# A change to a kernel

A Trainium2 kernel in raw Bass. Each change is traced through the code before it is run; then its result is given, and at the end why.

## The inputs

From the reference program:

~~~python
kernel_name = 'mk_adaln_d1_jaxref_r8_82b8c5'
_drawn_inputs = setup_inputs
def setup_inputs(seed: int=0):
    np.random.seed(seed)
    _w = jnp.asarray
    def _L0_attn_setup():
        import jax, jax.numpy as jnp
        import numpy as np
        NUM_HEADS = 16
        HEAD_DIM = 64
        NEG_INF = -1000000000.0
        def rotary_embedding(x, seq_len, head_dim):
            positions = jnp.arange(seq_len)
            dim_pairs = jnp.arange(0, head_dim, 2)
            freqs = 1.0 / 10000.0 ** (dim_pairs / head_dim)
            angles = positions[:, None] * freqs[None, :]
            cos = jnp.cos(angles)[:, None, :]
            sin = jnp.sin(angles)[:, None, :]
            x1 = x[..., ::2]
            x2 = x[..., 1::2]
            out1 = x1 * cos - x2 * sin
            out2 = x1 * sin + x2 * cos
            return jnp.stack([out1, out2], axis=-1).reshape(x.shape)
        key = jax.random.key(seed)
        k1, k2, k3 = jax.random.split(key, 3)
        batch, seq_len, embed_dim = (2, 256, 128)
        x = jax.random.normal(k1, (batch, seq_len, embed_dim), dtype=jnp.float32)
        W_qkv = jax.random.normal(k2, (embed_dim, 3 * NUM_HEADS * HEAD_DIM), dtype=jnp.float32) * 0.02
        W_out = jax.random.normal(k3, (NUM_HEADS * HEAD_DIM, embed_dim), dtype=jnp.float32) * 0.02
        return {'x': x, 'W_qkv': W_qkv, 'W_out': W_out}
    _L0_attn_in = _L0_attn_setup()
    def _L0_ffn_setup():
        import jax, jax.numpy as jnp
        import numpy as np
        B, S, H, E, K, I = (4, 256, 128, 8, 2, 512)
        GATE_EPS = 1e-06
        LN_EPS = 1e-05
        key = jax.random.key(seed)
        k0, k1, k2, k3 = jax.random.split(key, 4)
        x = jax.random.normal(k0, (B, S, H), jnp.float32)
        gate_w = jax.random.normal(k1, (E, H), jnp.float32) * np.float32(np.sqrt(2.0 / (H + E)))
        expert_bias = jnp.zeros((E,), jnp.float32)
        w_up = jax.random.normal(k2, (E, I, H), jnp.float32) * np.float32(np.sqrt(2.0 / (H + I)))
        w_down = jax.random.normal(k3, (E, H, I), jnp.float32) * np.float32(np.sqrt(2.0 / (H + I)))
        return {'x': x, 'gate_w': gate_w, 'expert_bias': expert_bias, 'w_up': w_up, 'w_down': w_down}
    _L0_ffn_in = _L0_ffn_setup()
    _L0_c = _w((lambda *s: np.random.randn(*s).astype(np.float32) * 0.05)(8, 128))
    _L0_wmod = _w((lambda *s: np.random.randn(*s).astype(np.float32) * 0.05)(128, 6 * 128) * 128 ** (-0.5))
    _d = {'L0_attn_x': _L0_attn_in['x'], 'L0_attn_W_qkv': _L0_attn_in['W_qkv'], 'L0_attn_W_out': _L0_attn_in['W_out'], 'L0_ffn_gate_w': _L0_ffn_in['gate_w'], 'L0_ffn_expert_bias': _L0_ffn_in['expert_bias'], 'L0_ffn_w_up': _L0_ffn_in['w_up'], 'L0_ffn_w_down': _L0_ffn_in['w_down'], 'L0_c': _L0_c, 'L0_wmod': _L0_wmod}
    _x0 = _d['L0_attn_x']
    _d['L0_attn_x'] = jax.random.normal(jax.random.fold_in(jax.random.key(seed), 1), (8, 512, 128), dtype=_x0.dtype)
    del _x0
    return _d
def setup_inputs(seed=0):
    import zlib
    import numpy as np
    out = dict(_drawn_inputs(seed))
    spreads = {'L0_ffn_expert_bias': (0.0, 0.1)}
    factors = {'L0_attn_W_qkv': 5.764, 'L0_attn_W_out': 6.161}
    for name, (base, spread) in spreads.items():
        noise = np.random.default_rng([zlib.crc32(name.encode()), seed]).standard_normal(out[name].shape)
        drawn = base * np.exp(spread * noise) if base else spread * noise
        out[name] = jnp.asarray(drawn.astype(out[name].dtype))
    for name, factor in factors.items():
        out[name] = (out[name] * factor).astype(out[name].dtype)
    return out
~~~

## The kernel

This version passes the check below. Parts that the changes do not touch are left out, as marked.

~~~python
from contextlib import ExitStack
import concourse.bass as bass
from concourse import mybir
F32 = mybir.dt.float32
F32R = mybir.dt.float32r
BF16 = mybir.dt.bfloat16
ACT = mybir.ActivationFunctionType
ALU = mybir.AluOpType
AX = mybir.AxisListType
P = 128
B, S, E = 8, 512, 128
NT = B * S // P
TB = S // P
NH, HD = 16, 64
HP = NH // 2
STEPS = B * HP
NX, I = 8, 512
IC = I // P
NQ = NT // 4
GROUPS = ((0, NQ), (NQ, NT))
WH = NX * I // 2
GATE_EPS, LN_EPS = 1e-6, 1e-5
# ... lines 23 to 25 left out
def wait(engine, semaphore, value):
    if not isinstance(value, int) or value > 0:
        engine.wait_ge(semaphore, value)
def in_pairs(engine, count, body):
    body(0, 0)
    body(1, 1)
    with engine.Fori(1, count // 2) as i:
        body(2 * i, 0)
        body(2 * i + 1, 1)
def adaln_kernel(nc, x_in, w_qkv, w_out, gate_w, expert_bias, w_up, w_down, c_t, w_mod,
                 cos_in, sin_in, ident_in, mask_in, rank_in, out):
    ctx = ExitStack()
    with ctx:
        def sem(name):
            return ctx.enter_context(nc.semaphore(name))
        def sb(scope, name, shape, dt=F32):
            return scope.enter_context(nc.sbuf_tensor(name, shape, dt))
        ps = ctx.enter_context(nc.psum_tensor("ps", [P, 8, 512], F32))
        x_all = sb(ctx, "x_all", [P, NT, E])
        h_hi = sb(ctx, "h_hi", [P, NT * P], F32R)
        h_lo = sb(ctx, "h_lo", [P, NT * P], F32R)
        rows4 = sb(ctx, "rows4", [B, 4, E])
        ident = sb(ctx, "ident", [P, P])
# ... lines 49 to 56 stand in the diff
            sem(n) for n in ("d_x0", "d_x1", "d_x2", "d_x3", "d_late", "d_e0", "d_e1", "d_e2", "d_e3"))
        d_x, d_e = (d_x0, d_x1, d_x2, d_x3), (d_e0, d_e1, d_e2, d_e3)
        def chain(engine, done, base=0):
            count = [base]
            def step(*instructions):
                for ins in instructions:
                    ins.then_inc(done, 1)
                    count[0] = count[0] + 1
                wait(engine, done, count[0])
            return step
        NORM_STEPS = 14
        HALF, OVER_E, EPS, MINUS_HALF, ONE_AND_HALF = range(5)
        NUMBERS = (0.5, 1.0 / E, LN_EPS, -0.5, 1.5)
        def norm_factors(step, e, st, mean_, rstd_, t):
            t0, t1, t2 = t
            def k(i):
                return numbers[:, i, 0:t0.shape[-1]]
            step(e.tensor_tensor(t0, st(1), st(4), op=ALU.subtract),
                 e.tensor_tensor(t1, st(1), st(4), op=ALU.add),
                 e.tensor_tensor(t2, st(2), st(5), op=ALU.add))
            step(e.tensor_tensor(t0, t0, k(HALF), op=ALU.mult),
                 e.tensor_tensor(mean_, t1, k(HALF), op=ALU.mult),
                 e.tensor_tensor(t2, t2, k(OVER_E), op=ALU.mult))
            step(e.tensor_tensor(t0, t0, t0, op=ALU.mult),
                 e.tensor_tensor(t2, t2, k(EPS), op=ALU.add))
            step(e.tensor_tensor(t1, t0, t2, op=ALU.add))
            step(e.tensor_tensor(t2, t1, k(MINUS_HALF), op=ALU.pow))
            step(e.tensor_tensor(t0, t2, t2, op=ALU.mult))
            step(e.tensor_tensor(t0, t0, t1, op=ALU.mult))
# ... lines 86 to 98 stand in the diff
                                      mean[:, bass.ds(b * TB + t, 1)], rstd[:, bass.ds(b * TB + t, 1)],
                                      ALU.subtract, ALU.mult)
            return ins
        att = ctx.enter_context(ExitStack())
        wq_hi = sb(att, "wq_hi", [P, HP * 384], F32R)
        wq_lo = sb(att, "wq_lo", [P, HP * 384], F32R)
        wo = sb(att, "wo", [P, HP * E])
        ga = sb(att, "ga", [P, B, E])
        cos = sb(att, "cos", [P, TB, 256])
        sin = sb(att, "sin", [P, TB, 256])
        ident_b = sb(att, "ident_b", [P, P], BF16)
        mask_b = sb(att, "mask_b", [P, P], BF16)
        with ExitStack() as ph:
            wq_f = sb(ph, "wq_f", [P, HP * 384])
            mask_f = sb(ph, "mask_f", [P, P])
            ct = sb(ph, "ct", [P, 3, B])
            wm = sb(ph, "wm", [P, 6 * E])
            mod1 = sb(ph, "mod1", [P, 2, B])
# ... lines 117 to 126 stand in the diff
                @block.sync
                def _(e):
                    e.dma_start(ct[:, 0, :], c_t).then_inc(d_c, 16)
                    xv = x_in.rearrange("(n p) f -> p n f", p=P)
                    for q in range(4):
                        e.dma_start(x_all[:, NQ * q:NQ * (q + 1), :], xv[:, NQ * q:NQ * (q + 1), :])\
                            .then_inc(d_x[q], 16)
                    e.dma_start(cos[:].rearrange("p t f -> p (t f)"), cos_in).then_inc(d_late, 16)
                    e.dma_start(sin[:].rearrange("p t f -> p (t f)"), sin_in).then_inc(d_late, 16)
                    e.dma_start(wo[:].rearrange("p (h f) -> p h f", h=HP),
                                w_out.rearrange("(h p) f -> p h f", p=P)).then_inc(d_late, 16)
                @block.scalar
                def _(e):
                    e.dma_start(wm[:], w_mod).then_inc(d_m, 16)
                    e.dma_start(ident[:], ident_in).then_inc(d_i, 16)
                    e.dma_start(wq_f[:], w_qkv).then_inc(d_w, 16)
# ... lines 143 to 154 stand in the diff
                        wait(e, s_lo, b - 1)
                        wait(e, s_pause, b)
                        e.copy(pause[:, 1:2], pause[:, 0:1]).then_inc(s_pause, 1)
                        e.activation(ht[:, par, :], ps[:, par, :], ACT.Identity, bias=shift,
                                     scale=scale).then_inc(s_ht, 1)
                    in_pairs(e, B, batch)
                @block.tensor
                def _(e):
                    wait(e, s_silu, 1)
                    wait(e, d_m, 16)
                    for i in range(2):
                        e.matmul(ps[:, 3, i * B:(i + 1) * B], wm[:, i * E:(i + 1) * E], ct[:, 1, :], start=True,
                                 stop=True).then_inc(s_mm, 1)
                    e.matmul(ps[0:B, 2, :], ct[:, 1, :], wm[:, 2 * E:], start=True, stop=True).then_inc(s_mm, 1)
                    wait(e, d_i, 16)
                    wait(e, s_rows, 1)
                    for b in range(B):
                        mm = e.matmul(ps[:, 4 + b // TB, b % TB * E:(b % TB + 1) * E],
                                      ident[0:B, b:b + 1].to_broadcast([B, P]), rows4[:, 0, :], start=True, stop=True)
                    mm.then_inc(s_gb, 1)
                    def batch(b, par):
                        wait(e, s_xh, b + 1)
                        wait(e, s_ht, b - 1)
                        for t in range(TB):
                            mm = e.transpose(ps[:, par, t * P:(t + 1) * P], xh[:, par, t, :], ident[:])
                        mm.then_inc(s_tr, 1)
                    in_pairs(e, B, batch)
                @block.vector
                def _(e):
                    step = chain(e, s_dve)
                    wait(e, s_exp, 1)
                    step(e.tensor_scalar(ct[:, 1, :], ct[:, 1, :], 1.0, None, ALU.add))
                    step(e.reciprocal(ct[:, 2, :], ct[:, 1, :]))
                    e.tensor_tensor(ct[:, 1, :], ct[:, 0, :], ct[:, 2, :], op=ALU.mult).then_inc(s_silu, 1)
                    def tile_stats(first, last):
                        for n in range(first, last):
                            if n % NQ == 0:
                                wait(e, d_x[n // NQ], 16)
                            e.bn_stats(stats[:, n, :], x_all[:, n, :]).then_inc(s_st, 1)
                    tile_stats(0, NT // 2)
                    wait(e, s_mm, 3)
                    e.tensor_copy(mod1[:, 0, :], ps[:, 3, 0:B]).then_inc(s_mod, 1)
                    e.tensor_scalar(mod1[:, 1, :], ps[:, 3, B:2 * B], 1.0, None, ALU.add).then_inc(s_mod, 1)
                    step(e.tensor_copy(rows4[:].rearrange("b k f -> b (k f)"), ps[0:B, 2, :]))
                    step(e.tensor_scalar(rows4[:, 2, :], rows4[:, 2, :], 1.0, None, ALU.add))
                    for m in (0, 3):
                        src = rows4[:, m, :]
                        step(e.tensor_scalar(gt[:, 0], src, 0.0, 2.0, ALU.is_ge, ALU.mult),
                             e.scalar_tensor_tensor(out=gt[:, 1], in0=src, scalar=-1.0, in1=src,
                                                    op0=ALU.mult, op1=ALU.max))
                        step(e.tensor_scalar(gt[:, 0], gt[:, 0], -1.0, None, ALU.add))
                        ins = e.scalar_tensor_tensor(out=src, in0=gt[:, 1], scalar=0.25, in1=gt[:, 0],
                                                     op0=ALU.max, op1=ALU.mult)
                        if m == 0:
# ... lines 209 to 215 stand in the diff
                        wait(e, s_hi, b + 1)
# ... lines 217 to 228 stand in the diff
                    step(e.tensor_copy(ident_b[:], ident[:]), e.tensor_copy(mask_b[:], mask_f[:]))
                @block.gpsimd
                def _(e):
                    for i, number in enumerate(NUMBERS):
# ... lines 233 to 240 stand in the diff
            hb = [[sb(ph, f"hb{p}{q}", [P, S], F32R) for q in "hl"] for p in range(2)]
            raw = [sb(ph, f"raw{p}", [P, TB, 384]) for p in range(2)]
            rot = sb(ph, "rot", [P, TB, 256])
            qk = sb(ph, "qk", [P, TB, 256])
            qt = [[sb(ph, f"qt{p}{q}", [P, S], F32R) for q in "hl"] for p in range(2)]
            kt = [[sb(ph, f"kt{p}{q}", [P, S], F32R) for q in "hl"] for p in range(2)]
            prob = sb(ph, "prob", [P, 4, S])
            probt = [sb(ph, f"probt{p}", [P, 2, TB, S]) for p in range(2)]
            nmax = sb(ph, "nmax", [P, 2, NU])
            den = sb(ph, "den", [P, 2, NU])
            rden = sb(ph, "rden", [P, NU])
            rrep = sb(ph, "rrep", [P, TB, 2, HD])
            ones = sb(ph, "ones", [P, NU])
            wog = sb(ph, "wog", [P, E])
            ot = sb(ph, "ot", [P, S])
            s_hb = [sem("b_hb0"), sem("b_hb1")]
            (p_prj, p_tr, p_s, p_pt, p_o, p_r, p_out, a_raw, a_hi, a_exp, a_pt, a_r,
             v_max, v_pt, v_cos, v_lo, v_rden, v_ot, v_acc, g_sin, g_rot, g_rep, g_one, g_wo) = (
                sem("b_" + n) for n in (
                    "prj", "tr", "s", "pt", "o", "r", "out", "araw", "ahi", "aexp", "apt",
# ... lines 261 to 269 left out
            def work_bank(k):
                return ps[:, k % 2, :]
            def pe_project(e, n, par, t):
# ... lines 273 to 281 left out
                hi, lo = (hb[nxt][q][:, t * P:(t + 1) * P] for q in range(2))
                e.matmul(o, hi, wq_hi[:, cols], start=True, stop=False)
                e.matmul(o, hi, wq_lo[:, cols], start=False, stop=False)
                e.matmul(o, lo, wq_hi[:, cols], start=False, stop=True).then_inc(p_prj, 1)
            def pe_turn(e, n, which):
# ... lines 287 to 289 left out
                for t in range(TB):
                    mm = e.transpose(work_bank(which)[:, t * P:(t + 1) * P],
                                     qk[:, t, which * P:(which + 1) * P], ident[:])
                mm.then_inc(p_tr, 1)
            def pe_scores(e, n, par, u):
# ... lines 295 to 300 left out
                o = ps[:, bank_s + u % 2, 0:w]
                rows = slice(j * HD, (j + 1) * HD)
                cols = slice(i * P, (i + 1) * P)
                e.matmul(o, qt[par][0][rows, cols], kt[par][0][rows, 0:w], start=True, stop=False)
                e.matmul(o, qt[par][1][rows, cols], kt[par][0][rows, 0:w], start=False, stop=False)
                e.matmul(o, qt[par][0][rows, cols], kt[par][1][rows, 0:w], start=False, stop=False)
                e.matmul(ps[:, bank_s + u % 2, w - P:w], ident_b[:], mask_b[:], start=False,
                         stop=True).then_inc(p_s, 1)
            def pe_turn_prob(e, n, u):
                wait(e, a_exp, NU * n + u + 1)
                wait(e, *(stored(n, u - 2) if u >= 2 else stored(n - 1, NU + u - 2)))
                for kk in range(UNITS[u][1] + 1):
                    mm = e.transpose(ps[:, bank_pt + u % 2, kk * P:(kk + 1) * P],
                                     prob[:, u % 4, kk * P:(kk + 1) * P], ident[:])
                mm.then_inc(p_pt, 1)
            def pe_values(e, n, par):
# ... lines 317 to 319 left out
                for kk in range(TB):
                    for j in range(2):
                        mm = e.matmul(ps[j * HD:(j + 1) * HD, bank_o, kk * P:S],
                                      raw[par][:, kk, 256 + j * HD:256 + (j + 1) * HD],
                                      probt[par][:, j, kk, kk * P:S], start=(kk == 0), stop=(kk == TB - 1))
                mm.then_inc(p_o, 1)
            def pe_turn_sum(e, n):
                wait(e, g_rep, n + 1)
                wait(e, v_acc, n)
                for i in range(TB):
                    mm = e.transpose(ps[:, bank_r, i * P:(i + 1) * P],
                                     rrep[:, i, :, :].rearrange("p j f -> p (j f)"), ident[:])
                mm.then_inc(p_r, 1)
            def pe_out(e, n):
                wait(e, g_wo, n + 1)
                wait(e, v_ot, n + 1)
                for t in range(TB):
                    mm = e.matmul(ps[:, bank_r, t * P:(t + 1) * P], ot[:, t * P:(t + 1) * P],
                                  wog[:], start=True, stop=True)
                mm.then_inc(p_out, 1)
# ... lines 340 to 344 left out
            PE_ORDER = [("scores", 0, NOW), ("scores", 1, NOW), ("turn_prob'", 7, BEFORE), ("project", 0, AFTER),
# ... lines 346 to 348 left out
                        ("scores", 5, NOW), ("turn", 0, AFTER), ("turn", 1, AFTER), ("turn_prob", 4, NOW),
                        ("scores", 6, NOW), ("turn_prob", 5, NOW), ("scores", 7, NOW), ("out", 0, BEFORE),
                        ("turn_prob", 6, NOW)]
            PE_PARTS = {
# ... lines 353 to 359 left out
                "turn": lambda e, n, par, which: pe_turn(e, n, which)}
            def act_raw(e, n, par, t):
# ... lines 362 to 365 left out
                e.copy(raw[1 - par][:, t, :], work_bank(t)[:, 0:384]).then_inc(a_raw, 1)
            def act_hi(e, n, par, which):
# ... lines 368 to 371 left out
                e.copy(dst[:], work_bank(which)).then_inc(a_hi, 1)
            def act_exp(e, n, par, u):
# ... lines 374 to 379 left out
                e.activation(prob[:, u % 4, 0:width(u)], ps[:, bank_s + u % 2, 0:width(u)], ACT.Exp,
                             bias=nmax[:, par, u:u + 1],
                             accum_out=den[:, par, 2 * i + j:2 * i + j + 1]).then_inc(a_exp, 1)
            def store_prob(e, n, par, u, copy):
# ... lines 384 to 387 left out
                copy(probt[par][:, j, 0:i + 1, i * P:(i + 1) * P],
                     ps[:, bank_pt + u % 2, 0:width(u)].rearrange("p (k q) -> p k q", q=P))\
                    .then_inc(stored(0, u)[0], 1)
            def act_r(e, n):
                wait(e, p_r, n + 1)
                wait(e, p_out, n)
                e.copy(ot[:], ps[:, bank_r, :]).then_inc(a_r, 1)
            ACT_ORDER = [("exp", 0, NOW), ("store'", 7, BEFORE), ("exp", 1, NOW), ("raw", 0, AFTER),
                         ("raw", 1, AFTER), ("store", 0, NOW), ("exp", 2, NOW), ("raw", 2, AFTER), ("exp", 3, NOW),
                         ("raw", 3, AFTER), ("sum", 0, BEFORE), ("exp", 4, NOW), ("store", 3, NOW), ("exp", 5, NOW),
                         ("hi", 0, AFTER), ("hi", 1, AFTER), ("store", 4, NOW), ("exp", 6, NOW), ("exp", 7, NOW)]
            ACT_PARTS = {
                "store'": lambda e, n, par, u: store_prob(e, n - 1, 1 - par, u, e.copy),
                "store": lambda e, n, par, u: store_prob(e, n, par, u, e.copy),
                "exp": act_exp,
                "raw": act_raw,
                "sum": lambda e, n, par, _: act_r(e, n - 1),
                "hi": act_hi}
            def dve_max(e, n, par, u):
                wait(e, p_s, NU * n + u + 1)
                e.tensor_reduce(nmax[:, par, u:u + 1], ps[:, bank_s + u % 2, 0:width(u)], AX.X, ALU.max,
                                negate=True).then_inc(v_max, 1)
            def dve_cos(e, n, par, half):
# ... lines 411 to 414 left out
                e.tensor_tensor(qk[:, t, :], raw[1 - par][:, t, 0:256], cos[:, t, :], op=ALU.mult).then_inc(v_cos, 1)
            def dve_lo(e, n, par, which):
                wait(e, a_hi, 2 * (n + 1) + which + 1)
                hi, lo = (qt, kt)[which][1 - par]
                e.tensor_tensor(lo[:], work_bank(which), hi[:], op=ALU.subtract).then_inc(v_lo, 1)
            def dve_rden(e, n, par):
                wait(e, a_exp, NU * (n + 1))
                wait(e, g_rep, n)
                e.reciprocal(rden[:], den[:, par, :]).then_inc(v_rden, 1)
            def dve_ot(e, n):
                wait(e, a_r, n + 1)
                wait(e, p_o, n + 1)
                e.tensor_tensor(ot[:], ps[:, bank_o, :], ot[:], op=ALU.mult).then_inc(v_ot, 1)
            def dve_acc(e, n):
                wait(e, p_out, n + 1)
                wait(e, v_acc, n)
                dst = x_all[:, bass.ds((n // HP) * TB, TB), :]
                e.tensor_tensor(dst, ps[:, bank_r, :].rearrange("p (t f) -> p t f", t=TB), dst,
                                op=ALU.add).then_inc(v_acc, 1)
# ... lines 434 to 446 left out
            def pool_rep(e, n):
                wait(e, v_rden, n + 1)
                wait(e, p_r, n)
                e.tensor_tensor(rrep[:].rearrange("p t j f -> p (t j) f"),
                                rden[:].unsqueeze(2).to_broadcast([P, NU, HD]),
                                ones[:].unsqueeze(2).to_broadcast([P, NU, HD]), op=ALU.mult).then_inc(g_rep, 1)
            def pool_rotate(e, n, par, half):
# ... lines 454 to 459 left out
                for k in range(2):
                    e.tensor_tensor(part(rot, k), part(raw[1 - par], 1 - k), part(sin, k), op=ALU.mult)\
# ... lines 462 to 464 left out
                e.tensor_tensor(qk[:, t, :], qk[:, t, :], rot[:, t, :], op=ALU.add).then_inc(g_rot, 1)
            def pool_wo(e, n):
                wait(e, p_out, n)
                e.tensor_tensor(wog[:], wo[:, bass.ds((n % HP) * E, E)],
                                ga[:, bass.ds(n // HP, 1), :].rearrange("p a f -> p (a f)"),
                                op=ALU.mult).then_inc(g_wo, 1)
# ... lines 471 to 475 left out
            def all_steps(e, table, parts):
# ... lines 477 to 480 left out
                with e.Fori(1, (STEPS - 2) // 2) as i:
# ... lines 482 to 485 left out
            with nc.Block() as block:
                @block.sync
                def _(e):
                    def load(m, par):
                        cols = bass.ds(e.snap((m // HP) * S) if not isinstance(m, int) else (m // HP) * S, S)
                        wait(e, p_prj, 4 * (m - 1))
                        for q, src in enumerate((h_hi, h_lo)):
# ... lines 493 to 499 left out
                    with e.Fori(1, STEPS // 2) as i:
# ... lines 501 to 519 left out
        ffn = ctx.enter_context(ExitStack())
        mod = sb(ffn, "mod", [P, B, 3, E])
        logits = sb(ffn, "logits", [P, NT, NX])
        share = sb(ffn, "share", [P, NT, NX])
        expo = sb(ffn, "expo", [P, NT, NX])
        r8 = sb(ffn, "r8", [P, 2, NT, NX])
        r1 = sb(ffn, "r1", [P, 4, NT])
        best, place, total, under = (r1[:, i, :] for i in range(4))
        rank = sb(ffn, "rank", [P, NX])
        w3_hi, w3_lo = sem("w3_hi"), sem("w3_lo")
        def over(a):
            return a.unsqueeze(2).to_broadcast([P, NT, NX])
        def part(q):
            cols = slice(q % 2 * WH, (q % 2 + 1) * WH)
            return w_raw[:, q % 3, :], (wu, wd)[q // 2][0][:, cols], (wu, wd)[q // 2][1][:, cols]
        wu = [sb(ffn, f"wu{q}", [P, NX * I], F32R) for q in "hl"]
        wd = [sb(ffn, f"wd{q}", [P, NX * IC * E], F32R) for q in "hl"]
        with ExitStack() as ph:
            gate_sb = sb(ph, "gate_sb", [P, NX])
            bias_sb = sb(ph, "bias_sb", [P, NX])
# ... lines 540 to 550 stand in the diff
                e.tensor_tensor(lo, raw_, hi, op=ALU.subtract).then_inc(s_wlo, 1)
            with nc.Block() as block:
                @block.sync
                def _(e):
                    e.dma_start(gate_sb[:], gate_w).then_inc(d_k, 16)
                    e.dma_start(rank[:], rank_in).then_inc(d_k, 16)
                    e.dma_start(bias_sb[:], expert_bias.partition_broadcast(P)).then_inc(d_k, 16)
                    wait(e, s_wlo, 1)
# ... lines 559 to 566 stand in the diff
                def _(e):
                    def high(q):
                        raw_, hi, lo = part(q)
                        wait(e, d_e[q], 16)
# ... lines 571 to 577 stand in the diff
                        wait(e, s_tr, b + 1)
                        wait(e, s_lo, b - 1)
                        wait(e, s_lg, b - 1)
                        wait(e, s_pause, b)
                        e.copy(pause[:, 1:2], pause[:, 0:1]).then_inc(s_pause, 1)
                        e.activation(ht[:, par, :], ps[:, par, :], ACT.Identity, bias=shift,
# ... lines 584 to 598 stand in the diff
                @block.tensor
                def _(e):
# ... lines 601 to 630 stand in the diff
                        e.tensor_copy(h_hi[:, bass.ds(b * S, S)], ht[:, par, :]).then_inc(s_hi, 1)
                        wait(e, s_hi, b + 1)
                        e.tensor_tensor(h_lo[:, bass.ds(b * S, S)], ht[:, par, :], h_hi[:, bass.ds(b * S, S)],
                                        op=ALU.subtract).then_inc(s_lo, 1)
                        wait(e, s_lg, b + 1)
                        e.tensor_tensor(logits[:, bass.ds(b * TB, TB), :],
                                        ps[:, 2 + par, 0:TB * NX].rearrange("p (t x) -> p t x", x=NX),
# ... lines 638 to 649 stand in the diff
                    wait(e, s_lgs, B + 1)
                    e.tensor_tensor(r8[:, 0], logits[:], over(best), op=ALU.subtract).then_inc(s_top, 1)
        with ExitStack() as ph:
            NC = NX * IC
            hf = sb(ph, "hf", [P, 4, S])
            hh = sb(ph, "hh", [P, 4, S], F32R)
            hl = sb(ph, "hl", [P, 4, S], F32R)
            st4 = sb(ph, "st4", [P, TB, 6])
            m4 = sb(ph, "m4", [P, TB])
            r4 = sb(ph, "r4", [P, TB])
            t4 = sb(ph, "t4", [P, 3, TB])
            acc = sb(ph, "acc", [P, NT, E])
            h2 = sb(ph, "h2", [P, TB, E])
            y4 = sb(ph, "y4", [P, TB, E])
            yt = sb(ph, "yt", [P, 2, S])
            (p_up, p_dn, p_ty, a_y, a_ge, a_hi, v_hi, v_lo, v_acc, v_st, v_y, v_xh, g_nf, g_f, g_h, g_y, d_out) = (
                sem("d_" + n) for n in ("up", "dn", "ty", "ay", "ge", "ahi", "hi", "lo", "acc", "st", "y", "vxh", "gnf", "gf", "gh", "gy", "out"))
            s_rt, g_lo = sem("d_rt"), sem("d_glo")
# ... lines 668 to 673 left out
            def router(e):
                rk = rank[:].unsqueeze(1).to_broadcast([P, NT, NX])
                first, t = r8[:, 0], r8[:, 1]
                step = chain(e, s_rt)
                step(e.tensor_reduce(total, expo[:], AX.X, ALU.add),
                     e.scalar_tensor_tensor(out=t, in0=expo[:], scalar=1.0, in1=rk, op0=ALU.is_equal, op1=ALU.mult))
                step(e.tensor_reduce(place, t, AX.X, ALU.max))
                step(e.tensor_tensor(first, rk, over(place), op=ALU.is_equal))
                step(e.scalar_tensor_tensor(out=expo[:], in0=first, scalar=-2.0, in1=expo[:], op0=ALU.mult, op1=ALU.add))
                step(e.tensor_reduce(best, expo[:], AX.X, ALU.max))
                step(e.tensor_tensor(t, expo[:], over(best), op=ALU.is_equal),
                     e.scalar_tensor_tensor(out=under, in0=total, scalar=GATE_EPS, in1=best, op0=ALU.mult, op1=ALU.add))
                step(e.tensor_tensor(t, t, rk, op=ALU.mult),
                     e.tensor_scalar(under, under, 1.0, None, ALU.add))
                step(e.tensor_reduce(place, t, AX.X, ALU.max),
                     e.reciprocal(total, under))
                step(e.tensor_tensor(t, rk, over(place), op=ALU.is_equal))
                step(e.tensor_tensor(t, t, over(best), op=ALU.mult))
                step(e.tensor_tensor(t, t, first, op=ALU.add))
                step(e.tensor_tensor(share[:], t, over(total), op=ALU.mult))
            bank_y, bank_t = 4, 6
            def up(e, n, k):
                g = NC * n + k
                wait(e, a_ge, g - 3)
                o = ps[:, k % 4, :]
# ... lines 699 to 703 left out
            def down(e, n, k):
# ... lines 705 to 712 left out
                w = slice(k * E, (k + 1) * E)
                o = ps[:, bank_y + x % 2, :]
# ... lines 715 to 717 left out
            def turn_y(e, n, x):
                wait(e, a_y, NX * n + x + 1)
                wait(e, v_acc, NX * n + x - 1)
                for t in range(TB):
                    mm = e.transpose(ps[:, bank_t + x % 2, t * P:(t + 1) * P], yt[:, x % 2, t * P:(t + 1) * P],
                                     ident[:])
                mm.then_inc(p_ty, 1)
# ... lines 725 to 741 left out
            def store_y(e, n, x):
                wait(e, p_dn, NC * n + IC * (x + 1))
                wait(e, p_ty, NX * n + x - 1)
                e.copy(yt[:, x % 2, :], ps[:, bank_y + x % 2, :]).then_inc(a_y, 1)
            def act4(e, n, now=True, before=True):
                for k in range(NC):
                    if now:
# ... lines 749 to 753 left out
                        e.activation(hf[:, k % 4, :], ps[:, k % 4, :], ACT.Gelu).then_inc(a_ge, 1)
                        if isinstance(n, int) and n == 0 and k == BY_POOL - 1:
                            wait(e, d_e[3], 16)
                            e.copy(part(3)[1], part(3)[0]).then_inc(w3_hi, 1)
                        if k % 2 or (isinstance(n, int) and n == 0 and k < BY_POOL):
                            wait(e, a_ge, g + 1)
                            wait(e, p_dn, g - 3)
                            e.copy(hh[:, k % 4, :], hf[:, k % 4, :]).then_inc(a_hi, 1)
                    each(k, LAG + 1, now, before, n, lambda m, x: store_y(e, m, x))
            def add_up(e, n, x):
                wait(e, p_ty, NX * n + x + 1)
                wait(e, v_acc, NX * n + x)
                for t in range(TB):
                    dst = acc[:, bass.ds(n * TB + t, 1), :].rearrange("p a f -> p (a f)")
                    src = ps[:, bank_t + x % 2, t * P:(t + 1) * P]
                    wt = share[:, bass.ds(n * TB + t, 1), x:x + 1].rearrange("p a f -> p (a f)")
                    if x == 0:
                        ins = e.tensor_scalar(dst, src, wt, None, ALU.mult)
                    else:
                        ins = e.scalar_tensor_tensor(out=dst, in0=src, scalar=wt, in1=dst, op0=ALU.mult, op1=ALU.add)
                ins.then_inc(v_acc, 1)
            def dve4(e, n, now=True, before=True):
                for k in range(NC):
                    if now and k == 0 and isinstance(n, int) and n == 0:
                        router(e)
                    if now and not (isinstance(n, int) and n == 0 and k < BY_POOL):
# ... lines 780 to 788 left out
                        e.tensor_tensor(hl[:, k % 4, :], hf[:, k % 4, :], hh[:, k % 4, :],
                                        op=ALU.subtract).then_inc(v_lo, 1)
# ... lines 791 to 795 left out
                    if before and k == 6:
# ... lines 797 to 799 left out
                        for t in range(TB):
                            e.bn_stats(st4[:, t, :], acc[:, bass.ds(m * TB + t, 1), :].rearrange("p a f -> p (a f)"))\
                                .then_inc(v_st, 1)
                    if before and k == 13:
# ... lines 804 to 806 left out
                        for t in range(TB):
                            ts = e.tensor_scalar(y4[:, t, :], acc[:, bass.ds(m * TB + t, 1), :].rearrange("p a f -> p (a f)"),
                                                 m4[:, t:t + 1], r4[:, t:t + 1], ALU.subtract, ALU.mult)
                        ts.then_inc(v_y, 1)
            def pool4(e, m):
                rows = bass.ds(m * TB, TB)
                def over(k):
                    return mod[:, bass.ds(m, 1), k:k + 1, :].rearrange("p a c f -> p (a c) f")\
                        .to_broadcast([P, TB, E])
                step = chain(e, g_h, 2 * m)
                wait(e, v_xh, m + 1)
                step(e.tensor_tensor(h2[:], h2[:], over(1), op=ALU.mult))
                step(e.tensor_tensor(h2[:], h2[:], over(0), op=ALU.add))
                wait(e, v_st, TB * (m + 1))
                wait(e, v_y, m)
                norm_factors(chain(e, g_f, NORM_STEPS * m), e, lambda k: st4[:, :, k], m4[:], r4[:],
                             [t4[:, i, :] for i in range(3)]).then_inc(g_nf, 1)
                wait(e, v_y, m + 1)
                step = chain(e, g_y, 3 * m)
                step(e.tensor_tensor(y4[:], y4[:], h2[:], op=ALU.add))
                step(e.tensor_tensor(y4[:], y4[:], over(2), op=ALU.mult))
                step(e.tensor_tensor(x_all[:, rows, :], x_all[:, rows, :], y4[:], op=ALU.add))
# ... lines 829 to 834 left out
            with nc.Block() as block:
# ... lines 836 to 845 left out
                def _(e):
                    for k in range(BY_POOL):
                        wait(e, a_hi, k + 1)
                        wait(e, p_dn, k - 3)
                        e.tensor_tensor(hl[:, k % 4, :], hf[:, k % 4, :], hh[:, k % 4, :],
                                        op=ALU.subtract).then_inc(g_lo, 1)
                    wait(e, w3_hi, 1)
                    e.tensor_tensor(part(3)[2], part(3)[0], part(3)[1], op=ALU.subtract).then_inc(w3_lo, 1)
# ... lines 854 to 857 left out
                def _(e):
                    ov = out.rearrange("(n p) f -> p n f", p=P)
                    with e.Fori(0, B) as m:
                        wait(e, g_y, 3 * m + 3)
                        e.dma_start(ov[:, bass.ds(m * TB, TB), :], x_all[:, bass.ds(m * TB, TB), :]).then_inc(d_out, 16)
                    wait(e, d_out, 16 * B)
# ... lines 864 to 903 left out
~~~

## The check

Each version is built for the chip and then run in the instruction-level simulator with its race detector on. The run must end, and the outputs must be finite and agree with the reference within bounds. A version can fail by a data race, a semaphore race, a deadlock, NaN or inf, wrong values, a read of memory that it has not written, or a refusal by the build. The simulator fills memory that was never written with NaN and refuses most reads of bytes that still belong to an earlier tile. The race detector takes semaphore waits and drains, with what follows from them, as order. Queue order serves between TensorE's matmuls and transposes, except in the row-tile case below; on another engine it does not order a compute instruction's write after an earlier compute instruction's read, whatever the distance. It also counts as data races, when nothing orders them, two engines on one PSUM bank and 32-partition quadrant, reads included; two matmuls from different row tiles of one tiling mode into one bank and quadrant; and two Pool instructions in which different Q7 cores both read or both write the same 16 partitions, the cores being counted from each operand's start partition. A wait on an engine's compute instruction covers its earlier compute instructions. Most reads of SBUF or PSUM bytes last written under another tensor's name are refused, padding included.

## Change 1, to the kernel above

~~~diff
--- before.py
+++ after.py
@@ -49,8 +49,8 @@
         stats = sb(ctx, "stats", [P, NT, 6])
         mean = sb(ctx, "mean", [P, NT])
         rstd = sb(ctx, "rstd", [P, NT])
-        tmp = sb(ctx, "tmp", [P, 3, NT - NQ])
-        numbers = sb(ctx, "numbers", [P, 5, NT - NQ])
+        tmp = sb(ctx, "tmp", [P, 4, NT])
+        numbers = sb(ctx, "numbers", [P, 5, TB])
         pause = sb(ctx, "pause", [P, 2])
         w_raw = sb(ctx, "w_raw", [P, 3, WH])
         (d_x0, d_x1, d_x2, d_x3, d_late, d_e0, d_e1, d_e2, d_e3) = (
@@ -86,13 +86,39 @@
             step(e.tensor_tensor(t0, t0, k(MINUS_HALF), op=ALU.mult))
             step(e.tensor_tensor(t0, t0, k(ONE_AND_HALF), op=ALU.add))
             return e.tensor_tensor(rstd_, t2, t0, op=ALU.mult)
-        def group_factors(e, g, ready, done, finished):
+        def factors_begin(step, e, st, mean_, t):
+            t0, t1, t2 = t
+            step(e.tensor_tensor(t0, st(1), st(4), op=ALU.subtract),
+                 e.tensor_tensor(t1, st(1), st(4), op=ALU.add),
+                 e.tensor_tensor(t2, st(2), st(5), op=ALU.add))
+            step(e.tensor_scalar(mean_, t1, 0.5, None, ALU.mult),
+                 e.tensor_tensor(t0, t0, t0, op=ALU.mult),
+                 e.tensor_scalar(t2, t2, 1.0 / E, LN_EPS, ALU.mult, ALU.add))
+            return e.scalar_tensor_tensor(out=t1, in0=t0, scalar=0.25, in1=t2, op0=ALU.mult, op1=ALU.add)
+        def factors_end(step, e, rstd_, root, t):
+            t0, t1, t2 = t
+            step(e.reciprocal(t2, root))
+            step(e.tensor_tensor(t0, t2, t2, op=ALU.mult))
+            step(e.tensor_tensor(t0, t0, t1, op=ALU.mult))
+            step(e.tensor_scalar(t0, t0, -0.5, 1.5, ALU.mult, ALU.add))
+            return e.tensor_tensor(rstd_, t2, t0, op=ALU.mult)
+        def group(g):
             first, last = GROUPS[g]
             rows = slice(first, last)
-            wait(e, ready, last)
-            wait(e, finished, first // TB)
-            norm_factors(chain(e, done, NORM_STEPS * g), e, lambda k: stats[:, rows, k], mean[:, rows], rstd[:, rows],
-                         [tmp[:, i, 0:last - first] for i in range(3)]).then_inc(finished, (last - first) // TB)
+            return (lambda k: stats[:, rows, k]), mean[:, rows], rstd[:, rows], \
+                [tmp[:, i, rows] for i in range(3)], tmp[:, 3, rows], last
+        def group_begin(e, step, g, s_st, s_var):
+            st, mean_, rstd_, t, root, last = group(g)
+            wait(e, s_st, last)
+            factors_begin(step, e, st, mean_, t).then_inc(s_var, 1)
+        def group_end(e, step, g, s_root):
+            st, mean_, rstd_, t, root, last = group(g)
+            wait(e, s_root, g + 1)
+            step(factors_end(step, e, rstd_, root, t))
+        def group_root(e, g, s_var, s_root):
+            st, mean_, rstd_, t, root, last = group(g)
+            wait(e, s_var, g + 1)
+            e.activation(root, t[1], ACT.Sqrt).then_inc(s_root, 1)
         def normalise(e, b, out_):
             for t in range(TB):
                 ins = e.tensor_scalar(out_[:, t, :], x_all[:, bass.ds(b * TB + t, 1), :].rearrange("p a f -> p (a f)"),
@@ -117,10 +143,10 @@
             gt = sb(ph, "gt", [B, 2, E])
             xh = sb(ph, "xh1", [P, 2, TB, E])
             ht = sb(ph, "ht1", [P, 2, S])
-            (d_c, d_m, d_w, d_i, d_k, s_exp, s_silu, s_mm, s_mod, s_rows, s_ga, s_st, s_dve, s_pool, s_nf, s_xh,
+            (d_c, d_m, d_w, d_i, d_k, s_exp, s_silu, s_mm, s_mod, s_rows, s_ga, s_st, s_dve, s_var, s_root, s_xh,
              s_tr, s_hi, s_ht, s_lo, s_whi, s_wlo, s_gb, s_num, s_pause) = (
                 sem("a_" + n) for n in (
-                    "dc", "dm", "dw", "di", "dk", "exp", "silu", "mm", "mod", "rows", "ga", "st", "dve", "pool", "nf",
+                    "dc", "dm", "dw", "di", "dk", "exp", "silu", "mm", "mod", "rows", "ga", "st", "dve", "var", "root",
                     "xh", "tr", "hi", "ht", "lo", "whi", "wlo", "gb",
                     "num", "pause"))
             with nc.Block() as block:
@@ -143,12 +169,15 @@
                     e.dma_start(mask_f[:], mask_in).then_inc(d_k, 16)
                     wait(e, d_c, 16)
                     e.activation(ct[:, 1, :], ct[:, 0, :], ACT.Exp, scale=-1.0).then_inc(s_exp, 1)
+                    group_root(e, 0, s_var, s_root)
                     wait(e, d_w, 16)
                     e.copy(wq_hi[:], wq_f[:]).then_inc(s_whi, 1)
+                    group_root(e, 1, s_var, s_root)
                     wait(e, s_gb, 1)
                     e.copy(ga[:].rearrange("p b f -> p (b f)"),
                            ps[:, 4:6, :].rearrange("p b f -> p (b f)")).then_inc(s_ga, 1)
                     wait(e, s_mod, 2)
+                    wait(e, s_num, 6)
                     def batch(b, par):
                         shift, scale = (mod1[:, i, bass.ds(b, 1)] for i in range(2))
                         wait(e, s_tr, b + 1)
@@ -209,7 +238,11 @@
                             step(ins)
                         else:
                             ins.then_inc(s_rows, 1)
+                    group_begin(e, step, 0, s_st, s_var)
+                    wait(e, s_var, 1)
+                    group_end(e, step, 0, s_root)
                     tile_stats(NT // 2, NT)
+                    group_begin(e, step, 1, s_st, s_var)
                     def low(b, par):
                         wait(e, s_ht, b + 1)
                         e.tensor_copy(h_hi[:, bass.ds(b * S, S)], ht[:, par, :]).then_inc(s_hi, 1)
@@ -217,12 +250,16 @@
                         e.tensor_tensor(h_lo[:, bass.ds(b * S, S)], ht[:, par, :], h_hi[:, bass.ds(b * S, S)],
                                         op=ALU.subtract).then_inc(s_lo, 1)
                     def batch(b, par):
-                        wait(e, s_nf, b + 1)
                         wait(e, s_tr, b - 1)
                         normalise(e, b, xh[:, par]).then_inc(s_xh, 1)
                         if not isinstance(b, int) or b > 0:
                             low(b - 1, 1 - par)
-                    in_pairs(e, B, batch)
+                    batch(0, 0)
+                    batch(1, 1)
+                    group_end(e, step, 1, s_root)
+                    with e.Fori(1, B // 2) as i:
+                        batch(2 * i, 0)
+                        batch(2 * i + 1, 1)
                     low(B - 1, (B - 1) % 2)
                     wait(e, d_i, 16)
                     wait(e, d_k, 16)
@@ -233,8 +270,6 @@
                         e.memset(numbers[:, i, :], number).then_inc(s_num, 1)
                     e.memset(pause[:], 0.0).then_inc(s_num, 1)
                     wait(e, s_num, 6)
-                    for g in range(len(GROUPS)):
-                        group_factors(e, g, s_st, s_pool, s_nf)
                     wait(e, s_whi, 1)
                     e.tensor_tensor(wq_lo[:], wq_f[:], wq_hi[:], op=ALU.subtract).then_inc(s_wlo, 1)
         with ExitStack() as ph:
@@ -540,11 +575,12 @@
             modt = sb(ph, "modt", [P, 2, B])
             xh = sb(ph, "xh3", [P, 2, TB, E])
             ht = sb(ph, "ht3", [P, 2, S])
-            (d_k, s_st, s_dve, s_pool, s_nf, s_rt, s_rtc, s_mb, s_mbc, s_xh, s_tr, s_hi, s_ht, s_lo, s_lg, s_lgs,
+            (d_k, s_st, s_dve, s_var, s_root, s_rt, s_rtc, s_mb, s_mbc, s_xh, s_tr, s_hi, s_ht, s_lo, s_lg, s_lgs,
              s_whi, s_wlo, s_top, s_e,
              s_pause) = (
-                sem("c_" + n) for n in ("dk", "st", "dve", "pool", "nf", "rt", "rtc", "mb", "mbc", "xh", "tr", "hi",
+                sem("c_" + n) for n in ("dk", "st", "dve", "var", "root", "rt", "rtc", "mb", "mbc", "xh", "tr", "hi",
                                         "ht", "lo", "lg", "lgs", "whi", "wlo", "top", "e", "pause"))
+            EARLY = 5
             def low_weight(e, q):
                 raw_, hi, lo = part(q)
                 wait(e, s_whi, q + 1)
@@ -559,8 +595,6 @@
                     e.dma_start(w_raw[:, 0, :], w_down[:, WH:]).then_inc(d_e[3], 16)
                 @block.gpsimd
                 def _(e):
-                    for g in range(len(GROUPS)):
-                        group_factors(e, g, s_st, s_pool, s_nf)
                     for q in range(3):
                         low_weight(e, q)
                 @block.scalar
@@ -571,7 +605,15 @@
                         e.copy(hi, raw_).then_inc(s_whi, 1)
                     wait(e, s_rt, 1)
                     e.copy(modt[:].rearrange("p k b -> p (k b)"), ps[:, 7, 0:2 * B]).then_inc(s_rtc, 1)
+                    group_root(e, 0, s_var, s_root)
                     high(0)
+                    group_root(e, 1, s_var, s_root)
+                    def spread(first, last):
+                        for b in range(first, last):
+                            wait(e, s_mb, b + 1)
+                            e.copy(mod[:, b, :, :].rearrange("p k f -> p (k f)"), ps[:, 4 + b % 3, 0:3 * E])\
+                                .then_inc(s_mbc, 1)
+                    spread(0, EARLY)
                     wait(e, s_rtc, 1)
                     def batch(b, par):
                         shift, scale = (modt[:, i, bass.ds(b, 1)] for i in range(2))
@@ -584,15 +626,12 @@
                                      scale=scale).then_inc(s_ht, 1)
                     batch(0, 0)
                     batch(1, 1)
+                    spread(EARLY, B)
                     high(1)
                     high(2)
                     with e.Fori(1, B // 2) as i:
                         batch(2 * i, 0)
                         batch(2 * i + 1, 1)
-                    for b in range(B):
-                        wait(e, s_mb, b + 1)
-                        e.copy(mod[:, b, :, :].rearrange("p k f -> p (k f)"), ps[:, 4 + b % 3, 0:3 * E])\
-                            .then_inc(s_mbc, 1)
                     wait(e, s_top, 1)
                     e.activation(expo[:].rearrange("p n x -> p (n x)"), r8[:, 0].rearrange("p n x -> p (n x)"),
                                  ACT.Exp).then_inc(s_e, 1)
@@ -601,30 +640,50 @@
                     for i in range(2):
                         mm = e.transpose(ps[:, 7, i * B:(i + 1) * B], rows4[:, 1 + i, :], ident[0:B, 0:B])
                     mm.then_inc(s_rt, 1)
-                    wait(e, d_k, 48)
-                    def batch(b, par):
+                    def spread(first, last):
+                        for b in range(first, last):
+                            wait(e, s_mbc, b - 2)
+                            e.matmul(ps[:, 4 + b % 3, 0:3 * E], ident[0:B, b:b + 1].to_broadcast([B, P]),
+                                     rows4[:, 1:4, :].rearrange("b k f -> b (k f)"), start=True, stop=True)\
+                                .then_inc(s_mb, 1)
+                    def turn(b, par):
                         wait(e, s_xh, b + 1)
                         wait(e, s_ht, b - 1)
                         for t in range(TB):
                             mm = e.transpose(ps[:, par, t * P:(t + 1) * P], xh[:, par, t, :], ident[:])
                         mm.then_inc(s_tr, 1)
+                    def gate(b, par):
                         wait(e, s_ht, b + 1)
                         wait(e, s_lgs, b - 1)
                         for t in range(TB):
                             mm = e.matmul(ps[:, 2 + par, t * NX:(t + 1) * NX], ht[:, par, t * P:(t + 1) * P],
                                           gate_sb[:], start=True, stop=True)
                         mm.then_inc(s_lg, 1)
-                    in_pairs(e, B, batch)
-                    for b in range(B):
-                        wait(e, s_mbc, b - 2)
-                        e.matmul(ps[:, 4 + b % 3, 0:3 * E], ident[0:B, b:b + 1].to_broadcast([B, P]),
-                                 rows4[:, 1:4, :].rearrange("b k f -> b (k f)"), start=True, stop=True)\
-                            .then_inc(s_mb, 1)
+                    spread(0, EARLY)
+                    wait(e, d_k, 48)
+                    turn(0, 0)
+                    turn(1, 1)
+                    gate(0, 0)
+                    spread(EARLY, B)
+                    gate(1, 1)
+                    turn(2, 0)
+                    turn(3, 1)
+                    gate(2, 0)
+                    with e.Fori(2, B // 2) as i:
+                        turn(2 * i, 0)
+                        gate(2 * i - 1, 1)
+                        turn(2 * i + 1, 1)
+                        gate(2 * i, 0)
+                    gate(B - 1, (B - 1) % 2)
                 @block.vector
                 def _(e):
                     step = chain(e, s_dve)
-                    for n in range(NT):
-                        e.bn_stats(stats[:, n, :], x_all[:, n, :]).then_inc(s_st, 1)
+                    for g, (first, last) in enumerate(GROUPS):
+                        for n in range(first, last):
+                            e.bn_stats(stats[:, n, :], x_all[:, n, :]).then_inc(s_st, 1)
+                        group_begin(e, step, g, s_st, s_var)
+                    wait(e, s_var, 2)
+                    group_end(e, step, 0, s_root)
                     wait(e, d_k, 48)
                     def low(b, par):
                         wait(e, s_ht, b + 1)
@@ -638,12 +697,16 @@
                                         bias_sb[:].unsqueeze(1).to_broadcast([P, TB, NX]),
                                         op=ALU.add).then_inc(s_lgs, 1)
                     def batch(b, par):
-                        wait(e, s_nf, b + 1)
                         wait(e, s_tr, b - 1)
                         normalise(e, b, xh[:, par]).then_inc(s_xh, 1)
                         if not isinstance(b, int) or b > 0:
                             low(b - 1, 1 - par)
-                    in_pairs(e, B, batch)
+                    batch(0, 0)
+                    batch(1, 1)
+                    group_end(e, step, 1, s_root)
+                    with e.Fori(1, B // 2) as i:
+                        batch(2 * i, 0)
+                        batch(2 * i + 1, 1)
                     low(B - 1, (B - 1) % 2)
                     wait(e, s_lgs, B)
                     e.tensor_reduce(best, logits[:], AX.X, ALU.max).then_inc(s_lgs, 1)
~~~

### Trace

1. The hunks in order:
   - `tmp` goes from [P,3,24] to [P,4,32]; `numbers` from [P,5,24] to [P,5,4].
   - `group_factors` (Pool) becomes `factors_begin`, `factors_end` and `group`, with `group_begin`/`group_end` on Vector and `group_root` on Scalar.
   - Phase 1 semaphores `pool`, `nf` become `var`, `root`.
   - Phase 1 Scalar gains two `group_root` calls and `wait(e, s_num, 6)`.
   - Phase 1 Vector gains begin/end calls, drops `wait(e, s_nf, b + 1)` and writes `in_pairs` out, with the second `group_end` between batch 1 and the Fori. Pool loses the factors.
   - Phase 3 gets the same swap.
   - Phase 3 `spread` (banks 4 to 6, `s_mb`, `s_mbc`) moves early and is cut at `EARLY = 5`. The tensor batch splits into `turn` (banks 0, 1) and `gate` (banks 2, 3) in a new order.

2. Shapes and space. NT = 32, NQ = 8, groups (0,8) and (8,32). The two buffers go from 288 + 480 to 512 + 80 bytes per partition, so they shrink. Does any remaining reader need more than four columns of `numbers`? The remaining printed `norm_factors` call is in `pool4`, whose `t4[:, i, :]` has TB = 4 columns, so `k(i)` reads `numbers[:, i, 0:4]`. That fits, and `e.memset(numbers[:, i, :], number)` still fills it.

3. Is the arithmetic unchanged? Old: t0 = ((m1-m4)/2)², t2 = (M2a+M2b)/E + eps, and t1 their sum. New: t0 = (m1-m4)², then `in0=t0, scalar=0.25, in1=t2` with mult and add gives the same t1. `mean_` is 0.5·(m1+m4). Then Sqrt, reciprocal r, and r·(1.5 - 0.5·r²·v): one Newton step as before. The Trainium skill's page on ScalarE gives Sqrt a loose budget but a measured 58 ULP, and the Newton step shrinks that error quadratically. Values agree.

4. Hazards inside the factors on Vector. Queue order does not protect these, so each reuse needs a wait.
   - The first `step` waits for t0, t1, t2. The second writes mean, t0 and t2 in separate instructions, none touching another's output, and waits.
   - The last instruction of `factors_begin` writes t1 after mean's read of t1 has been waited on; it increments `s_var`.
   - `factors_end` overwrites t2 and t0, which that instruction reads. `wait(e, s_root, g + 1)` follows Scalar's `wait(e, s_var, g + 1)`, so that read is finished.
   - Each later line is inside `step`, and `step(factors_end(...))` makes rstd visible before `normalise`.
   
   The root sits in `tmp[:, 3, rows]`, written by Scalar and read after `s_root`. Group columns are disjoint. Closed by those waits.

5. Counts. `s_st` rises by one per bn_stats on one engine. Phase 1 group 0 waits for 8 after 16 were issued; group 1 waits for 32 after `tile_stats(16, 32)`, with the x DMAs waited on at n = 0, 8, 16 and 24. The chain counter is a Python number, and every `step` call stays outside the Fori loops, so `s_dve` targets stay right. `s_var` and `s_root` reach 1 then 2, each from one engine.

6. Phase 1 cycle? Scalar after Exp stops at `s_var >= 1`. Vector reaches it through `s_exp` (done), stats, and `s_mm >= 3` from Tensor, which needs `s_silu` and the wm load. No Scalar step is in between. Vector then needs `s_root >= 1`, given next. Scalar does wq_hi, then needs `s_var >= 2`, which Vector sends before batch 0. Batch 1 calls `low(0, 0)`, needing `s_ht >= 1`; by then Scalar can pass root 1, ga (`s_gb`, after `s_rows`, already sent) and `s_mod`. `group_end(1)` finds root 2. Batch 2 reads tiles 8 to 11, whose rstd is now complete. No cycle.

7. What did `s_nf` also carry? It ordered Pool's memset of `pause` before Scalar's `e.copy(pause[:, 1:2], pause[:, 0:1])`, through Vector and Tensor. That path is gone. The new `wait(e, s_num, 6)` on Scalar covers five numbers plus the pause memset, so the copy reads filled memory. Pool's wq_lo still waits on `s_whi`, after Scalar's wait on `d_w`.

8. Phase 3, Vector and Scalar start. Vector runs stats 0 to 7, begin 0, stats 8 to 31, begin 1 with no outside dependence. Scalar: modt copy after `s_rt`, root 0, `high(0)`, root 1, then `spread(0, 5)`. Pool's `low_weight` needs only `s_whi` in the printed lines.

9. Phase 3 `spread` banks. Tensor b = 0, 1, 2 write banks 4, 5, 6. b = 3 waits `s_mbc >= 1` before bank 4, and b = 4 waits 2 before bank 5. After `gate(0, 0)`, b = 5, 6, 7 wait 3, 4, 5, all supplied by Scalar's first five copies. Scalar copies b only after `s_mb >= b + 1`. So bank reuse is always behind the reader. The stationary operand always starts at partition 0 (`ident[0:B, ...]`), so row tiles do not differ in start.

10. Does the cut at five lock Scalar and Tensor? Tensor: turn 0, turn 1, gate 0 (needs `s_ht >= 1`), spread 5 to 7, gate 1. Scalar: spread 0 to 4, batch 0 (`s_tr >= 1`), batch 1 (`s_tr >= 2`, other waits nonpositive), then spread 5 to 7. Tensor's gate 0 needs only Scalar batch 0, so spread 5 starts. Vector's batch 1 sends `s_xh` 2 before `low(0)` waits for `s_lg >= 1`, so turn 1 is never blocked by that gate.

11. Further trips.
   - Vector batch 2 waits `s_tr >= 1`, sends `s_xh` 3; `low(1)` needs `s_lg` 2, which gate 1 sends ahead of turn 2. Batch 3 sends `s_xh` 4; turn 3 runs, then gate 2 with `s_ht >= 3`, `s_lgs >= 1`. Scalar batch 2 needs `s_tr` 3, `s_lo` 1, `s_lg` 1: all met.
   - i = 2: turn 4 (`s_xh` 5, `s_ht` 3); gate 3 (`s_ht` 4, `s_lgs` 2); turn 5 needs `s_xh` 6, sent after Vector's `low(3)` gets `s_lg` 4 from gate 3, earlier on the queue. Gate 4 (`s_ht` 5, `s_lgs` 3).
   - i = 3: turn 6, gate 5, turn 7, gate 6; then gate 7 with `s_ht` 8, `s_lgs` 6. Eight of each, with `s_lg` ending at 8.

12. Reuse under that order. Turn b overwrites bank par after `s_ht >= b - 1`, when Scalar has read batch b-2. Gate b overwrites bank 2+par after `s_lgs >= b - 1`. Scalar rewrites ht[par] after `s_lo >= b - 1` and `s_lg >= b - 1`, the latter covering gate b-2's read. `gate(2 * i - 1, 1)` uses odd parity correctly. xh[par] is rewritten after `s_tr >= b - 1`. All sides hold.

13. Operands. Sqrt reads and writes fp32 SBUF from partition 0; the Vector operands likewise. The moved `mod` copies only read PSUM from Scalar. The left-out lines in between are not seen, but the printed ones do not use the removed names.

14. Weighing: no fault was found. The riskiest new access is Scalar's `pause` read with its old ordering removed, and `wait(e, s_num, 6)` closes it; next is the split `spread`, closed by `wait(e, s_mbc, b - 2)`. The forecast is that the version passes.

Verdict before the run: it passes the check (chance of passing: 90 in 100).

### Result

The version passed the check.

## Why change 1 passed

A near version failed with a data race:

~~~text
RaceCondition: Single-core race (core 0)
READ(pause) without proper synchronization with prior op WRITE(pause) which is Pool instruction #10, but this READ is only synchronized with Pool instructions through #4.
Prior Instruction I-477 :  PL Memset out=[dt.float32@pause_set:[[2, 128], [1, 2]]] mode=Const constant=0  update:S[a_num]++1
Current Instruction I-78 : ACT TensorCopy wait:S[a_tr]>=1 out=[dt.float32@pause_set+1:[[2, 128], [1, 1]]] in=[dt.float32@pause_set:[[2, 128], [1, 1]]]  update:S[a_pause]++1
~~~

From that version to this one:

~~~diff
--- before.py
+++ after.py
@@ -178,4 +178,5 @@
                            ps[:, 4:6, :].rearrange("p b f -> p (b f)")).then_inc(s_ga, 1)
                     wait(e, s_mod, 2)
+                    wait(e, s_num, 6)
                     def batch(b, par):
                         shift, scale = (mod1[:, i, bass.ds(b, 1)] for i in range(2))
~~~

The place most easily broken is `pause`. Pool fills it with `e.memset(pause[:], 0.0).then_inc(s_num, 1)`, and Scalar reads it in `e.copy(pause[:, 1:2], pause[:, 0:1])`. In the earlier kernel Pool waited on `s_num` for 6, then ran the factors and incremented `s_nf`. Vector's `wait(e, s_nf, b + 1)` passed that order to `s_xh`, Tensor to `s_tr`, Scalar to the copy. The change moves the factors to Vector and deletes that wait, so `s_tr` no longer implies anything about the memset.

The near version shows it. The message pairs I-477, the Pool Memset with `update:S[a_num]++1`, with I-78, the ACT TensorCopy whose printed wait is `S[a_tr]>=1`. The only differing line is `wait(e, s_num, 6)`. Five increments come from `NUMBERS` and one from `pause`, so 6 can be met only when all six memsets are done.

The deciding rule is the check's: semaphore waits and drains, with what follows from them, count as order. The architecture page agrees that engines run in parallel and synchronize only through semaphores.

Among the other waits that the change relies on are `wait(e, s_root, g + 1)`, `wait(e, s_var, g + 1)`, `wait(e, s_mbc, b - 2)` and those inside `step`. A chip was not run.

The trace in hindsight. The forecast was right. Step 7 decided it: it found the order that went with `s_nf` and closed it with `wait(e, s_num, 6)`, the line the near version lacks. Step 10 is false in saying of Scalar batch 1 "other waits nonpositive": `wait(e, s_pause, b)` is 1 there, met by batch 0's own copy, so no lock follows. Step 11's list for Scalar batch 2 likewise omits `s_pause` 2, which batch 1's copy meets. The sizes (288 + 480 to 512 + 80), the `s_mbc` values 1 to 5 and the `s_lg` total of 8 recount correctly. The pass settles, for the simulator, the doubts over cycles in both phases and over bank reuse. Steps 8 and 13 kept to the printed lines.

To carry over. When work moves off an engine and the wait on its result is deleted, list every earlier access of that engine which the wait also ordered, here a memset of a scratch tile read by a third engine, and find a new order for each that a later access relies on and nothing else orders.
